# A change to a kernel

A Trainium2 kernel in raw Bass. Each change is traced through the code before it is run; then its result is given, and at the end why.

## The inputs

From the reference program:

~~~python
kernel_name = 'mk_gnn_resnorm_d1_gnn_r8_7d9113'
_drawn_inputs = setup_inputs
def setup_inputs(seed: int=0):
    np.random.seed(seed)
    _w = jnp.asarray
    def _rec_inputs():
        import jax
        import jax.numpy as jnp
        _gk = jax.random.key(seed)
        x = -0.000202 + 1 * jax.random.normal(jax.random.fold_in(_gk, 1), (6250, 128), jnp.float32)
        src = jax.random.randint(jax.random.fold_in(_gk, 2), (100000,), 0, 6250, jnp.int32)
        dst = jax.random.randint(jax.random.fold_in(_gk, 3), (100000,), 0, 6250, jnp.int32)
        _o = jnp.argsort(dst, stable=True)
        src = src[_o]
        dst = dst[_o]
        edge_attr_10 = 0.000254407 + 0.99978 * jax.random.normal(jax.random.fold_in(_gk, 11), (100000, 10), jnp.float32)
        return (x, src, dst, edge_attr_10)
    x, src, dst, edge_attr_10 = _rec_inputs()
    def _L0_gnn_setup():
        import jax, jax.numpy as jnp
        import numpy as np
        N_NODES = 6250
        N_EDGES = 100000
        NODE_DIM = 128
        EDGE_DIM = 10
        IN_DIM = 2 * NODE_DIM + EDGE_DIM
        BN_EPS = 1e-05
        key = jax.random.key(seed)
        ks = jax.random.split(key, 8)
        h = jax.random.normal(ks[0], (N_NODES, NODE_DIM), dtype=jnp.float32)
        edge_index = jax.random.randint(ks[1], (2, N_EDGES), 0, N_NODES, dtype=jnp.int64)
        edge_feat = jax.random.normal(ks[2], (N_EDGES, EDGE_DIM), dtype=jnp.float32)
        scale = 1.0 / np.sqrt(IN_DIM)
        gate_w = jax.random.normal(ks[3], (IN_DIM, NODE_DIM), dtype=jnp.float32) * scale
        gate_b = jax.random.normal(ks[4], (NODE_DIM,), dtype=jnp.float32) * scale
        cand_w = jax.random.normal(ks[5], (IN_DIM, NODE_DIM), dtype=jnp.float32) * scale
        cand_b = jax.random.normal(ks[6], (NODE_DIM,), dtype=jnp.float32) * scale
        bn_gamma = jnp.ones((NODE_DIM,), dtype=jnp.float32)
        bn_beta = jnp.zeros((NODE_DIM,), dtype=jnp.float32)
        return {'h': h, 'edge_index': edge_index, 'edge_feat': edge_feat, 'gate_w': gate_w, 'gate_b': gate_b, 'cand_w': cand_w, 'cand_b': cand_b, 'bn_gamma': bn_gamma, 'bn_beta': bn_beta}
    _L0_gnn_all = _L0_gnn_setup()
    _L0_gnn_in = {k: v for k, v in _L0_gnn_all.items() if k in ('gate_w', 'gate_b', 'cand_w', 'cand_b', 'bn_gamma', 'bn_beta')}
    del _L0_gnn_all
    return {'x': x, 'src': src, 'dst': dst, 'edge_attr_10': edge_attr_10, 'L0_gnn_gate_w': _L0_gnn_in['gate_w'], 'L0_gnn_gate_b': _L0_gnn_in['gate_b'], 'L0_gnn_cand_w': _L0_gnn_in['cand_w'], 'L0_gnn_cand_b': _L0_gnn_in['cand_b'], 'L0_gnn_bn_gamma': _L0_gnn_in['bn_gamma'], 'L0_gnn_bn_beta': _L0_gnn_in['bn_beta']}
def setup_inputs(seed=0):
    import zlib
    import numpy as np
    out = dict(_drawn_inputs(seed))
    spreads = {'L0_gnn_bn_gamma': (1.0, 0.2), 'L0_gnn_bn_beta': (0.0, 0.1)}
    factors = {'L0_gnn_gate_b': 8.0, 'L0_gnn_cand_b': 8.0}
    for name, (base, spread) in spreads.items():
        noise = np.random.default_rng([zlib.crc32(name.encode()), seed]).standard_normal(out[name].shape)
        drawn = base * np.exp(spread * noise) if base else spread * noise
        out[name] = jnp.asarray(drawn.astype(out[name].dtype))
    for name, factor in factors.items():
        out[name] = (out[name] * factor).astype(out[name].dtype)
    return out
~~~

## The kernel

This version passes the check below. Parts that the changes do not touch are left out, as marked.

~~~python
from contextlib import ExitStack
import concourse.bass as bass
from concourse import mybir
P = 128
ALU = mybir.AluOpType
ACT = mybir.ActivationFunctionType
F32 = mybir.dt.float32
BF16 = mybir.dt.bfloat16
I32 = mybir.dt.int32
U32 = mybir.dt.uint32
AX_X = mybir.AxisListType.X
BN_EPS = 1e-5
LN_EPS = 1e-5
def gnn_kernel(nc, x, src, dst, edge_attr, gate_w, gate_b, cand_w, cand_b, gamma, beta, out):
    N, D = x.shape
    E, A = edge_attr.shape
    D2 = 2 * D
    NB = -(-N // P)
    LAST = N - (NB - 1) * P
    assert D == P and NB % 2 == 1 and NB % 7 == 0
    CH = 17
    EP = -(-E // (P * 2 * CH)) * 2 * CH
    TAIL = E - (P - 1) * EP
    assert 0 < TAIL <= EP
    STAGES = EP // CH
    STAGES1 = 8
    COLS = [(0, STAGES1 * CH), (STAGES1 * CH, EP)]
    EARLY = NB - (STAGES - STAGES1)
    assert STAGES % 2 == 0 and STAGES1 % 2 == 0 and EARLY >= 4
    K = 6 * A
    LO = K // 2
    DST = LO + 1
    REC = DST + 1
    KB = K + 3
    G = 4
    RING = 4
    OHR = 8
    tiles = (E + NB * (P - 1)) // P
    GROUPS = -(-tiles // (G * OHR)) * OHR
    T = GROUPS * G
    ITERS = GROUPS // OHR
    GROWS = G * P
    SPARE = T * P
    assert EP - TAIL <= P
    GH = G.bit_length() - 1
    FILL = 8
    FROWS = T // FILL
    NCH = 7
    CB = NB // NCH
    CW = CB * D
    PE_BLOCKS = 16
    PE_SQUARES = 24
    LN_LAG = 5
    ACT_OUT = 5
    with ExitStack() as ctx:
        def sb(name, shape, dt=F32):
            return ctx.enter_context(nc.sbuf_tensor(name, shape, dt))
        def psum(name, shape, dt=F32):
            return ctx.enter_context(nc.psum_tensor(name, shape, dt))
        def sem(name):
            return ctx.enter_context(nc.semaphore(name))
        records = nc.dram_tensor("records", [SPARE + GROWS * P // G, REC], F32, kind="Internal").ap()
        dst_table = nc.dram_tensor("dst_table", [NB * P, D2], F32, kind="Internal").ap()
        ident = sb("ident", [P, P])
        below = sb("below", [P, P])
        upto = sb("upto", [P, P])
        ones = sb("ones", [P, P])
        node_iota = sb("node_iota", [P, P])
        tile_iota = sb("tile_iota", [NB, T])
        w_src = sb("w_src", [P, D2])
        w_dst = sb("w_dst", [P, D2])
        w_edge = sb("w_edge", [A + 1, D2])
        w_parts = sb("w_parts", [A + 1, 3, D2], BF16)
        w_stack = sb("w_stack", [KB, D2], BF16)
        ident_bf = sb("ident_bf", [P, P], BF16)
        minus_ident = sb("minus_ident", [P, P], BF16)
        gamma_row = sb("gamma_row", [1, D2])
        gb = sb("gb", [P, D2])
        ranking = sb("ranking", [P, 7 * EP])
        def rank_buf(k, dt=F32):
            return ranking[:, k * EP:(k + 1) * EP] if dt is F32 else ranking[:, k * EP:(k + 1) * EP].bitcast(dt)
        src_i, dst_i, lo_i, row_i = (rank_buf(k, I32) for k in range(4))
        lo_f, pos, spare = (rank_buf(k) for k in (4, 5, 6))
# ... lines 84 to 92 left out
        tile_block = sb("tile_block", [1, GROUPS, G])
        BITS = (NB - 1).bit_length()
        assert BITS * G <= 24
        packed = sb("packed", [1, GROUPS])
        group_blocks = sb("group_blocks", [1, GROUPS], I32)
        stage = sb("stage", [P, 2, CH, REC])
        stage_row = sb("stage_row", [P, 2, CH], I32)
        x_in = sb("x_in", [P, RING, D])
        x_t = sb("x_t", [P, 2, D])
        src_parts = sb("src_parts", [P, NB * 3 * D2], BF16)
        dst_out = sb("dst_out", [P, RING, D2])
        shared = sb("shared", [P, EP * A])
        attr = shared[:, :].rearrange("p (t a) -> p t a", a=A)
        rec = sb("rec", [P, RING, G, REC])
        assert RING * G * D2 + G * P <= 7 * EP
        hot_t = ranking[:, 7 * EP - G * P:].bitcast(BF16).rearrange("p (b n) -> p b n", b=2)
        dst_rows = ranking[:, 0:RING * G * D2].rearrange("p (r j d) -> p r j d", r=RING, j=G)
        hot = sb("hot", [P, OHR, G * P])
        assert FROWS * REC + 2 * D2 <= OHR * G * P
        fill = hot[:, :, :].rearrange("p u n -> p (u n)")[:, 0:FROWS * REC].rearrange("p (r c) -> p r c", c=REC)
        src_rest = hot[:, :, :].rearrange("p u n -> p (u n)")[:, OHR * G * P - 2 * D2:].rearrange("p (b d) -> p b d", b=2)
        attr_t = sb("attr_t", [KB, 2, G * P], BF16)
        GW = G * D2
        z = shared[:, 0:2 * GW].rearrange("p (s w) -> p s w", s=2)
        neg = shared[:, 2 * GW:4 * GW].rearrange("p (s w) -> p s w", s=2)
        parts = shared[:, 4 * GW:6 * GW].rearrange("p (s w) -> p s w", s=2)
        message = shared[:, 6 * GW:7 * GW].rearrange("p (s w) -> p s w", s=2)
        assert 7 * GW <= EP * A
# ... lines 121 to 125 left out
        BUF = (0, 1, 0, 1, 0, 1, 2)
# ... lines 127 to 140 left out
        z_ps = psum("z_ps", [P, 2, GW])
        hot_ps = psum("hot_ps", [P, G * P])
        attr_ps = psum("attr_ps", [P, G * P])
        sum_ps = psum("sum_ps", [P, 2, G * D])
        def src_ps(b):
            return z_ps[:, b, 0:D2]
        def dst_ps(b):
            return z_ps[:, b, 512:512 + D2]
        def src_part(nb, k):
            return src_parts[:, bass.ds(nb * (3 * D2) + k * D2, D2)]
        S = {}
        def mk(*names):
            for n in names:
                S[n] = sem(n)
            return [S[n] for n in names]
        (src_loaded, dst_loaded, attr_loaded, weights_loaded, consts_ready, gate_turned) = mk(
            "src_loaded", "dst_loaded", "attr_loaded", "weights_loaded", "consts_ready", "gate_turned")
        (cleared, src_split, counted, rows_ready, base_ps, base_step) = mk(
            "cleared", "src_split", "counted", "rows_ready", "base_ps", "base_step")
# ... lines 160 to 162 left out
        x_loaded = [sem(f"x_loaded{i}") for i in range(RING)]
        dst_stored = [sem(f"dst_stored{i}") for i in range(RING)]
        late_x_loaded = [sem(f"late_x_loaded{i}") for i in range(2)]
        late_dst_stored = [sem(f"late_dst_stored{i}") for i in range(2)]
        (x_turned, x_t_ready, maps_done, src_read, dst_read, rest_ready, middle_ready, low_ready) = mk(
            "x_turned", "x_t_ready", "maps_done", "src_read", "dst_read", "rest_ready", "middle_ready", "low_ready")
        (eq_done, scan_done, placed, idents_ready, w_split, w_stacked, attr_ps_ready, parts_staged) = mk(
            "eq_done", "scan_done", "placed", "idents_ready", "w_split", "w_stacked", "attr_ps_ready", "parts_staged")
        rec_loaded = [sem(f"rec_loaded{i}") for i in range(RING)]
        gathered = [sem(f"gathered{i}") for i in range(RING)]
        (hot_ready, turned, hot_t_ready, z_done, z_added, logs_ready, parts_ready, gate_ready,
         message_ready, summed, agg_added) = mk(
            "hot_ready", "turned", "hot_t_ready", "z_done", "z_added", "logs_ready", "parts_ready",
            "gate_ready", "message_ready", "summed", "agg_added")
# ... lines 177 to 191 left out
        def after(eng, semaphore, value):
            if not isinstance(value, int) or value > 0:
                eng.wait_ge(semaphore, value)
        U = OHR
        def steps(eng, lag, step, count=GROUPS, peeled=1):
            for it in range(peeled):
                for u in range(U):
                    step(it * U, u)
            if peeled < count // U:
                with eng.Fori(peeled, count // U) as it:
                    for u in range(U):
                        step(it * U, u)
            for u in range(count % U + lag):
                step(count - count % U, u)
        def live(base, u, lag, count=GROUPS):
            return not isinstance(base, int) or 0 <= base + u - lag < count
        def fills(base, u, lag, inc):
            return base * (inc // RING) + ((u - lag) // RING + 1) * inc
        def blocks_of(engine, g):
            word = nc.values_load(group_blocks[0:1, bass.ds(g, 1)], engines=(engine,), min_val=0, max_val=(1 << BITS * G) - 1,
                                  skip_runtime_bounds_check_because="each block was capped before they were packed")
            return [((word >> (BITS * j)) & ((1 << BITS) - 1)).with_bounds(min_val=0, max_val=NB - 1) for j in range(G)]
        block = ctx.enter_context(nc.Block())
        @block.sync
        def _(sp):
            sp.wait_ge(cleared, 1)
            sp.dma_start(src_i[0:P - 1, :], src[0:(P - 1) * EP].rearrange("(p t) -> p t", t=EP)).then_inc(src_loaded, 16)
            sp.dma_start(src_i[P - 1:P, 0:TAIL], src[(P - 1) * EP:E].rearrange("(p t) -> p t", p=1)).then_inc(src_loaded, 16)
            def load_block(base, u):
                nb, r = base + u, u % RING
                after(sp, x_turned, nb - RING + 1)
                sp.dma_start(x_in[:, r, :], x[bass.ds(nb * P, P), :]).then_inc(x_loaded[r], 16)
            def store_block(base, u):
                nb, r = base + u - 6, (u - 6) % RING
                sp.wait_ge(dst_read, nb + 1)
                sp.dma_start(dst_table[bass.ds(nb * P, P), :], dst_out[:, r, :]).then_inc(dst_stored[r], 16)
            def blocks_step(base, u):
                if live(base, u, 0, EARLY):
                    load_block(base, u)
                if live(base, u, 6, EARLY):
                    store_block(base, u)
                if base == 0 and u == 5:
                    sp.wait_ge(cleared, 4)
                    sp.dma_start(shared[0:P - 1, :], edge_attr[0:(P - 1) * EP, :].rearrange("(p t) a -> p (t a)", t=EP)).then_inc(attr_loaded, 16)
                    sp.dma_start(shared[P - 1:P, 0:TAIL * A], edge_attr[(P - 1) * EP:E, :].rearrange("(p t) a -> p (t a)", p=1)).then_inc(attr_loaded, 16)
                    sp.dma_start(dst_i[0:P - 1, :], dst[0:(P - 1) * EP].rearrange("(p t) -> p t", t=EP)).then_inc(dst_loaded, 16)
                    sp.dma_start(dst_i[P - 1:P, 0:TAIL], dst[(P - 1) * EP:E].rearrange("(p t) -> p t", p=1)).then_inc(dst_loaded, 16)
            steps(sp, 6, blocks_step, EARLY)
            sp.wait_ge(w_split, 5)
            for n, k in enumerate((0, 1, 2, 0, 1, 0)):
                sp.dma_start(w_stack[n * A:(n + 1) * A, :], w_parts[0:A, k, :]).then_inc(w_stacked, 16)
            for k in range(3):
                sp.dma_start(w_stack[K + k:K + k + 1, :], w_parts[A:A + 1, k, :]).then_inc(w_stacked, 16)
            def late_load(i, h, rows=P):
                nb = i * 2 + (EARLY + h)
                sp.wait_ge(x_turned, nb - 1)
                sp.dma_start(x_in[0:rows, h, :], x[bass.ds(nb * P, rows), :]).then_inc(late_x_loaded[h], 16)
            def late_store(i, h):
                nb = i * 2 + (EARLY + h)
                sp.wait_ge(dst_read, nb + 1)
                sp.dma_start(dst_table[bass.ds(nb * P, P), :], dst_out[:, h, :]).then_inc(late_dst_stored[h], 16)
            LATE = (NB - EARLY) // 2
# ... lines 254 to 268 left out
            def load_records(base, u):
                g, r = base + u, u % RING
                after(sp, z_added, g - RING + 1)
                sp.dma_start(rec[:, r, :, :].rearrange("p j c -> p (j c)"),
                             rec_in[bass.ds(g, 1)].rearrange("g p w -> (g p) w")).then_inc(rec_loaded[r], 16)
# ... lines 274 to 287 left out
        def _(pool):
            pool.iota(node_iota[:, :], pattern=[[1, P]], base=0, channel_multiplier=0,
                      allow_small_or_imprecise_dtypes=True).then_inc(consts_ready, 1)
            pool.iota(tile_iota[:, :], pattern=[[1, T]], base=0, channel_multiplier=0,
                      allow_small_or_imprecise_dtypes=True).then_inc(consts_ready, 1)
            pool.iota(pos[:, :], pattern=[[1, EP]], base=SPARE - TAIL, channel_multiplier=0,
                      allow_small_or_imprecise_dtypes=True).then_inc(consts_ready, 1)
            pool.memset(ones[:, :], 1.0).then_inc(consts_ready, 1)
            pool.memset(attr_t[:, :, :], 1.0).then_inc(consts_ready, 1)
            pool.wait_ge(consts_ready, 5)
            pool.affine_select(out=ident[:, :], in_=ones[:, :], compare_op=ALU.is_equal, fill=0.0, base=0,
                               pattern=[[-1, P]], channel_multiplier=1).then_inc(consts_ready, 1)
            pool.affine_select(out=below[:, :], in_=ones[:, :], compare_op=ALU.is_gt, fill=0.0, base=0,
                               pattern=[[1, P]], channel_multiplier=-1).then_inc(consts_ready, 1)
            pool.affine_select(out=upto[:, :], in_=ones[:, :], compare_op=ALU.is_ge, fill=0.0, base=0,
                               pattern=[[1, P]], channel_multiplier=-1).then_inc(consts_ready, 1)
            pool.wait_ge(gate_turned, 3)
            pool.tensor_copy(w_parts[:, 0, :], w_edge[:, :]).then_inc(w_split, 1)
            pool.wait_ge(w_split, 1)
            pool.tensor_tensor(w_edge[:, :], w_edge[:, :], w_parts[:, 0, :], ALU.subtract).then_inc(w_split, 1)
            pool.wait_ge(w_split, 2)
            pool.tensor_copy(w_parts[:, 1, :], w_edge[:, :]).then_inc(w_split, 1)
            pool.wait_ge(w_split, 3)
            pool.tensor_tensor(w_edge[:, :], w_edge[:, :], w_parts[:, 1, :], ALU.subtract).then_inc(w_split, 1)
            pool.wait_ge(w_split, 4)
            pool.tensor_copy(w_parts[:, 2, :], w_edge[:, :]).then_inc(w_split, 1)
            def split_table(base, u):
                s = base + u
                if live(base, u, 2, EARLY):
                    pool.wait_ge(src_read, s - 1)
                    pool.tensor_tensor(src_rest[:, u % 2, :], src_rest[:, u % 2, :], src_part(s - 2, 0), ALU.subtract).then_inc(rest_ready, 1)
                if live(base, u, 3, EARLY):
                    pool.wait_ge(middle_ready, s - 2)
                    pool.tensor_tensor(src_part(s - 3, 2), src_rest[:, (u - 3) % 2, :], src_part(s - 3, 1), ALU.subtract).then_inc(low_ready, 1)
            steps(pool, 3, split_table, EARLY)
            pool.wait_ge(filled, 16 * FILL)
            with pool.Fori(0, STAGES // 2) as i:
                for h in range(2):
                    pool.wait_ge(parts_staged, i * 6 + (h * 3 + 3))
                    pool.sem_inc(taken_up, 1)
                    for c in range(CH):
                        pool.indirect_dma_start(
                            out=records, out_offset=bass.IndirectOffsetOnAxis(ap=stage_row[:, h, c:c + 1], axis=0),
                            in_=stage[:, h, c, :], in_offset=None).then_inc(scattered[h], 16)
            def gather(g, r, it):
                pool.wait_ge(rec_loaded[r], it)
                pool.sem_inc(taken_up, 1)
                for j in range(G):
                    pool.indirect_dma_start(
                        out=dst_rows[:, r, j, :], out_offset=None, in_=dst_table,
                        in_offset=bass.IndirectOffsetOnAxis(ap=rec[:, r, j, DST:DST + 1].bitcast(I32), axis=0),
                    ).then_inc(gathered[r], 16)
# ... lines 340 to 346 left out
            def chunk(a, c):
                return a[:, c * CW:(c + 1) * CW]
            def node_scales(c):
                nodes = slice(c * CB, (c + 1) * CB)
                pool.wait_ge(mv_ready, 2 * c + 2)
                pool.wait_ge(f_rstd, 2 * c + 2)
                newton_step(pool, nc.gpsimd, node_rstd[:, nodes], node_var[:, nodes], node_newton[:, nodes], node_newton_done, 4 * c)
                pool.tensor_tensor(node_shift[:, nodes], node_mv[:, nodes, 0], node_rstd[:, nodes], ALU.mult).then_inc(node_product, 1)
                pool.wait_ge(node_product, c + 1)
                pool.tensor_scalar(node_shift[:, nodes], node_shift[:, nodes], -1.0, None, ALU.mult).then_inc(f_shift, 1)
            pool.wait_ge(xs_loaded, 32)
            pool.wait_ge(gb_ready, 1)
            for c in range(NCH):
                pool.tensor_tensor(chunk(x_beta, c).rearrange("p (b d) -> p b d", d=D), chunk(xs, c).rearrange("p (b d) -> p b d", d=D),
                                   gb[:, D:D2].unsqueeze(1).to_broadcast([P, CB, D]), ALU.add).then_inc(x_beta_ready, 1)
            for c in range(NCH):
                pool.wait_ge(f_log, c + 1)
# ... lines 364 to 369 left out
        def _(act):
            for k, (w, b) in enumerate(((gate_w, gate_b), (cand_w, cand_b))):
                cols = slice(k * D, (k + 1) * D)
                act.dma_start(w_src[:, cols], w[0:D, :]).then_inc(weights_loaded, 16)
                act.dma_start(w_dst[:, cols], w[D:2 * D, :]).then_inc(weights_loaded, 16)
                act.dma_start(w_edge[0:A, cols], w[2 * D:2 * D + A, :]).then_inc(weights_loaded, 16)
                act.dma_start(w_edge[A:A + 1, cols], b.rearrange("(a d) -> a d", a=1)).then_inc(weights_loaded, 16)
            act.dma_start(gamma_row[:, 0:D], gamma.rearrange("(a d) -> a d", a=1)).then_inc(weights_loaded, 16)
            act.dma_start(gamma_row[:, D:D2], beta.rearrange("(a d) -> a d", a=1)).then_inc(weights_loaded, 16)
            act.wait_ge(weights_loaded, 160)
            for w in (w_src, w_dst, w_edge):
                nc.scalar.activation(w[:, 0:D], w[:, 0:D], ACT.Copy, scale=-1.0).then_inc(gate_turned, 1)
            act.wait_ge(cleared, 3)
            rec_fill = records[0:SPARE, :].rearrange("(i p r) c -> i p (r c)", p=P, r=FROWS)
            for i in range(FILL):
                act.dma_start(rec_fill[i], fill[:, :, :].rearrange("p r c -> p (r c)")).then_inc(filled, 16)
            def evacuate(base, u):
                s = base + u
                if live(base, u, 0, EARLY):
                    b = u % 2
                    act.wait_ge(x_turned, s + 1)
                    after(act, maps_done, s - 1)
                    nc.scalar.copy(x_t[:, b, :], sum_ps[:, b, 0:P]).then_inc(x_t_ready, 1)
                if live(base, u, 2, EARLY):
                    nb, b, r = s - 2, u % 2, (u - 2) % RING
                    act.wait_ge(maps_done, s - 1)
                    after(act, low_ready, s - 3)
                    nc.scalar.copy(src_rest[:, b, :], src_ps(b))
                    nc.scalar.copy(src_part(nb, 0), src_ps(b)).then_inc(src_read, 1)
                    if live(base, u, 2 + RING, EARLY + RING):
                        act.wait_ge(dst_stored[r], fills(base, u, 2 + RING, 16))
                    nc.scalar.copy(dst_out[:, r, :], dst_ps(b)).then_inc(dst_read, 1)
                if live(base, u, 3, EARLY):
                    act.wait_ge(rest_ready, s - 2)
                    nc.scalar.copy(src_part(s - 3, 1), src_rest[:, (u - 3) % 2, :]).then_inc(middle_ready, 1)
            steps(act, 3, evacuate, EARLY)
            act.wait_ge(dst_loaded, 32)
            stage_bf = stage[:, :, :, :].bitcast(BF16)
            def stage_columns(t0, h, i):
                after(act, scattered[h], i * (16 * CH))
                cols = bass.ds(t0, CH)
                def part(first, copies, value):
                    act.wait_ge(attr_ps_ready, value)
                    nc.scalar.copy(stage_bf[:, h, :, first * A:(first + copies) * A].rearrange("p t (k a) -> p t k a", a=A),
                                   (attr_ps, hot_ps)[h][:, 0:CH * A].rearrange("p (t a) -> p t a", a=A).unsqueeze(2)
                                   .to_broadcast([P, CH, copies, A])).then_inc(parts_staged, 1)
                part(0, 3, i * 6 + (3 * h + 1))
                nc.scalar.copy(stage[:, h, :, LO:LO + 1].rearrange("p t c -> p (t c)"), lo_f[:, cols])
                nc.scalar.copy(stage[:, h, :, DST:DST + 1].bitcast(I32).rearrange("p t c -> p (t c)"), dst_i[:, cols])
                nc.scalar.copy(stage_row[:, h, :], row_i[:, cols])
                part(3, 2, i * 6 + (3 * h + 2))
                part(5, 1, i * 6 + (3 * h + 3))
            def late_block(i, h, rows=P):
                nb = i * 2 + (EARLY - STAGES1 + h)
                act.wait_ge(x_turned, nb + 1)
                act.wait_ge(maps_done, nb)
                nc.scalar.copy(x_t[:, h, 0:rows], sum_ps[:, h, 0:rows]).then_inc(x_t_ready, 1)
                act.wait_ge(maps_done, nb + 1)
                act.wait_ge(low_ready, nb)
                nc.scalar.copy(src_rest[:, h, :], src_ps(h))
                nc.scalar.copy(src_part(nb, 0), src_ps(h)).then_inc(src_read, 1)
                after(act, late_dst_stored[h], i * 16 - STAGES1 // 2 * 16)
                nc.scalar.copy(dst_out[:, h, :], dst_ps(h)).then_inc(dst_read, 1)
                act.wait_ge(rest_ready, nb + 1)
                nc.scalar.copy(src_part(nb, 1), src_rest[:, h, :]).then_inc(middle_ready, 1)
            act.wait_ge(rows_ready, 1)
            for k in range(STAGES1):
# ... lines 437 to 440 left out
            def later_stages(i, last=P):
                for h in range(2):
                    stage_columns(i * (2 * CH) + h * CH, h, i)
                    late_block(i, h, last if h else P)
# ... lines 445 to 449 left out
            def step(base, u):
                s = base + u
                b = (u - 1) % 2
                def log_part(n, to, source, function, **scaling):
                    if live(base, u, 3):
                        act.wait_ge(*((logs_ready, s * 3 + (n - 9)) if n else (z_added, s - 2)))
                        nc.scalar.activation(to[:, b, :], source[:, b, :], function, **scaling).then_inc(logs_ready, 1)
                if live(base, u, 3):
                    after(act, parts_ready, s - 4)
                log_part(0, neg, z, ACT.Abs)
                if live(base, u, 1):
                    act.wait_ge(turned, s)
                    after(act, z_done, s - 2)
                    nc.scalar.copy(hot_t[:, b, :], hot_ps[:, :])
                log_part(1, neg, neg, ACT.Exp, scale=-1.0)
                if live(base, u, 1):
                    nc.scalar.copy(attr_t[0:K, b, :], attr_ps[0:K, :]).then_inc(hot_t_ready, 1)
                log_part(2, neg, neg, ACT.Ln, bias=1.0)
                if live(base, u, 4):
                    b = (u - 4) % 2
                    act.wait_ge(parts_ready, s - 3)
                    gate = parts[:, b, :].rearrange("p (j d) -> p j d", d=D2)[:, :, 0:D]
                    nc.scalar.activation(gate, gate, ACT.Exp, scale=-1.0).then_inc(gate_ready, 1)
# ... lines 473 to 508 left out
        def _(dve):
            v = nc.vector
            v.memset(src_i[96:P, TAIL:EP], NB * P).then_inc(cleared, 1)
            v.memset(dst_i[96:P, TAIL:EP], 0).then_inc(cleared, 1)
            v.memset(fill[:, :, :], 0.0).then_inc(nstep, 1)
            dve.wait_ge(nstep, 1)
            v.memset(fill[:, :, LO:LO + 1], -1.0).then_inc(cleared, 1)
            v.memset(shared[96:P, TAIL * A:EP * A], 0.0).then_inc(cleared, 1)
            dve.wait_ge(src_loaded, 32)
            v.tensor_scalar(row_i[:, :], src_i[:, :], 7, None, ALU.logical_shift_right).then_inc(src_split, 1)
            dve.wait_ge(src_split, 1)
            v.tensor_copy(hi_f[:, :], row_i[:, :]).then_inc(src_split, 1)
            dve.wait_ge(src_split, 2)
            dve.wait_ge(consts_ready, 8)
            def count_seven(b0):
                for k in range(7):
                    b = b0 + k
                    after(dve, counted, b - 1 if k else b)
                    v.tensor_scalar(eqb[:, BUF[k], :], hi_f[:, :], node_iota[:, bass.ds(b, 1)], 0.0, ALU.is_equal, ALU.add,
                                    accum_out=count[:, bass.ds(b, 1)]).then_inc(counted, 1)
# ... lines 529 to 531 left out
            v.tensor_scalar(lo_i[:, :], src_i[:, :], P - 1, None, ALU.bitwise_and).then_inc(src_split, 1)
            v.tensor_copy(ident_bf[:, :], ident[:, :]).then_inc(idents_ready, 1)
            v.tensor_scalar(minus_ident[:, :], ident[:, :], -1.0, None, ALU.mult).then_inc(idents_ready, 1)
            dve.wait_ge(src_split, 3)
            v.tensor_copy(lo_f[:, :], lo_i[:, :]).then_inc(src_split, 1)
            dve.wait_ge(base_ps, 1)
            v.tensor_scalar(total_f[:, :], attr_ps[0:NB, NB:NB + 1], float(P - 1), None, ALU.add).then_inc(base_step, 1)
            dve.wait_ge(base_step, 1)
            v.tensor_copy(total_i[:, :], total_f[:, :]).then_inc(base_step, 1)
# ... lines 541 to 546 left out
            dve.wait_ge(base_ps, 2)
            v.tensor_scalar(first[:, :], attr_ps[:, 256:256 + NB], float(P), -1.0, ALU.mult, ALU.add).then_inc(base_step, 1)
            v.tensor_copy(block_end[:, :], attr_ps[0:NB, 256 + NB:257 + NB]).then_inc(base_step, 1)
            dve.wait_ge(base_step, 7)
# ... lines 551 to 555 left out
                def equal(b, k):
                    v.tensor_scalar(eq[:, k, t0:t1], hi_f[:, t0:t1], node_iota[:, bass.ds(b, 1)], None,
                                    ALU.is_equal).then_inc(eq_done, 1)
# ... lines 559 to 611 left out
            def step(base, u):
                s = base + u
                if live(base, u, 7):
                    at = blocks_of(mybir.EngineType.DVE, s - 7)
                def add_sum(j):
                    if live(base, u, 7):
                        if j == 0:
                            dve.wait_ge(summed, s - 6)
                        else:
                            dve.wait_ge(agg_added, (s - 7) * G + j)
                        part = agg[:, bass.ds(at[j] * D, D)]
                        v.tensor_tensor(part, part, sum_ps[:, (u - 7) % 2, j * D:(j + 1) * D], ALU.add).then_inc(agg_added, 1)
                if live(base, u, 3):
                    r, b = (u - 3) % RING, (u - 3) % 2
                    dve.wait_ge(gathered[r], fills(base, u, 3, 16 * G))
                    dve.wait_ge(z_done, s - 2)
                    after(dve, parts_ready, s - 4)
                    v.tensor_tensor(z[:, b, :], z_ps[:, b, :], dst_rows[:, r, :, :].rearrange("p j d -> p (j d)"),
                                    ALU.add).then_inc(z_added, 1)
                if live(base, u, 7):
                    after(dve, agg_added, (s - 7) * G)
                add_sum(0)
                if live(base, u, 0):
                    r = u % RING
                    dve.wait_ge(rec_loaded[r], fills(base, u, 0, 16))
                    after(dve, summed, s - OHR + 1)
                    v.tensor_tensor(hot[:, u, :].rearrange("p (j n) -> p j n", n=P),
                                    node_iota[:, :].unsqueeze(1).to_broadcast([P, G, P]),
                                    rec[:, r, :, LO:LO + 1].to_broadcast([P, G, P]), ALU.is_equal).then_inc(hot_ready, 1)
                add_sum(1)
                if live(base, u, 4):
                    b = (u - 4) % 2
                    dve.wait_ge(logs_ready, s * 3 - 9)
                    after(dve, message_ready, s - 5)
                    v.scalar_tensor_tensor(out=parts[:, b, :], in0=z[:, b, :], scalar=0.0, in1=neg[:, b, :], op0=ALU.max,
                                           op1=ALU.add).then_inc(parts_ready, 1)
                add_sum(2)
                if live(base, u, 5):
                    b = (u - 5) % 2
                    dve.wait_ge(gate_ready, s - 4)
                    after(dve, summed, s - 6)
                    halves = parts[:, b, :].rearrange("p (j d) -> p j d", d=D2)
                    v.tensor_tensor(message[:, b, :].rearrange("p (j d) -> p j d", d=D), halves[:, :, 0:D],
                                    halves[:, :, D:D2], ALU.mult).then_inc(message_ready, 1)
                add_sum(3)
            steps(dve, 7, step)
            def blocks(a, c):
                return a[:, c * CW:(c + 1) * CW].rearrange("p (b d) -> p b d", d=D)
            def over_blocks(a, b0, b1):
                return a[:, b0 * D:b1 * D].rearrange("p (b d) -> p d b", d=D)
            def every_block(a):
                return a.unsqueeze(1).to_broadcast([P, CB, D])
# ... lines 664 to 716 left out
        def _(pe):
            def tables(base, u):
                s = base + u
                if live(base, u, 0, EARLY):
                    r, b = u % RING, u % 2
                    pe.wait_ge(x_loaded[r], fills(base, u, 0, 16))
                    after(pe, x_t_ready, s - 1)
                    pe.transpose(sum_ps[:, b, 0:P], x_in[:, r, :], ident[:, :]).then_inc(x_turned, 1)
                if live(base, u, 1, EARLY):
                    b = (u - 1) % 2
                    pe.wait_ge(x_t_ready, s)
                    after(pe, src_read, s - 2)
                    after(pe, dst_read, s - 2)
                    pe.matmul(src_ps(b), x_t[:, b, :], w_src[:, :], start=True, stop=True)
                    pe.matmul(dst_ps(b), x_t[:, b, :], w_dst[:, :], start=True, stop=True).then_inc(maps_done, 1)
            def ranks_start():
                pe.wait_ge(counted, NB)
                pe.matmul(attr_ps[:, 0:NB], below[:, :], count[:, :], start=True, stop=True)
                pe.matmul(attr_ps[0:NB, NB:NB + 1], count[:, :], ones[:, 0:1], start=True, stop=True).then_inc(base_ps, 1)
                pe.wait_ge(base_step, 5)
                pe.matmul(attr_ps[:, 256:256 + NB], ones[0:NB, :], tiles_below[:, :], start=True, stop=True)
                pe.matmul(attr_ps[0:NB, 256 + NB:257 + NB], upto[0:NB, 0:NB], block_tiles[:, :], start=True, stop=True).then_inc(base_ps, 1)
            def early_tables(base, u):
                if base == 0 and u == RING:
                    ranks_start()
                tables(base, u)
            pe.wait_ge(consts_ready, 8)
            pe.wait_ge(weights_loaded, 160)
            pe.wait_ge(gate_turned, 3)
            steps(pe, 1, early_tables, EARLY)
            pe.wait_ge(base_step, 9)
            pe.wait_ge(x_t_ready, EARLY)
            for k in range(2):
                mm = pe.matmul(sum_ps[0:1, k, 0:T // 2], ones[0:NB, 0:1], begun[:, k * (T // 2):(k + 1) * (T // 2)],
                               start=True, stop=True)
            mm.then_inc(base_ps, 1)
            stage_bf = stage[:, :, :, :].bitcast(BF16)
            def split_columns(h, i):
                to = (attr_ps, hot_ps)[h][:, 0:CH * A]
                for k in range(3):
                    if k:
                        pe.wait_ge(parts_staged, i * 6 + (h * 3 + k))
                    else:
                        after(pe, parts_staged, i * 6 + (h * 3 - 3))
                    mm = pe.matmul(to, ident[:, :], shared[:, bass.ds(i * (2 * CH * A) + h * CH * A, CH * A)], start=True,
                                   stop=k == 0)
                    for n in range(k):
                        mm = pe.matmul(to, minus_ident[:, :], stage_bf[:, h, :, 3 * n * A:(3 * n + 1) * A], start=False,
                                       stop=n == k - 1)
                    mm.then_inc(attr_ps_ready, 1)
            def late_tables(i, h, rows=P):
                nb = i * 2 + (EARLY - STAGES1 + h)
                pe.wait_ge(late_x_loaded[h], i * 16 - (STAGES1 // 2 - 1) * 16)
                pe.transpose(sum_ps[:, h, 0:rows], x_in[0:rows, h, :], ident[0:rows, 0:rows]).then_inc(x_turned, 1)
                pe.wait_ge(x_t_ready, nb + 1)
                pe.wait_ge(src_read, nb)
                pe.wait_ge(dst_read, nb)
                pe.matmul(src_ps(h), x_t[:, h, :], w_src[:, :], start=True, stop=True)
                pe.matmul(dst_ps(h), x_t[:, h, :], w_dst[:, :], start=True, stop=True).then_inc(maps_done, 1)
            pe.wait_ge(idents_ready, 2)
            pe.wait_ge(attr_loaded, 32)
            for k in range(STAGES1):
                split_columns(k % 2, k // 2)
            pe.wait_ge(tile_blocks_ready, 1)
            pe.matmul(sum_ps[:, 0, 0:D2], ones[0:1, :], gamma_row[:, :], start=True, stop=True).then_inc(gb_ps, 1)
            pe.wait_ge(gb_ready, 1)
            def later_stages(i, last=P):
                for h in range(2):
                    split_columns(h, i)
                    late_tables(i, h, last if h else P)
            with pe.Fori(STAGES1 // 2, STAGES // 2 - 1) as i:
                later_stages(i)
            later_stages(STAGES // 2 - 1, LAST)
            pe.wait_ge(low_ready, NB)
            pe.wait_ge(w_stacked, 144)
            def step(base, u):
                s = base + u
                if live(base, u, 2):
                    at = blocks_of(mybir.EngineType.PE, s - 2)
                if live(base, u, 1):
                    pe.wait_ge(hot_ready, s)
                    after(pe, hot_t_ready, s - 1)
                    for j in range(G):
                        pe.transpose(hot_ps[:, j * P:(j + 1) * P], hot[:, (u - 1) % OHR, j * P:(j + 1) * P], ident[:, :])
                        mm = pe.matmul(attr_ps[0:K, j * P:(j + 1) * P], rec[:, (u - 1) % RING, j, 0:LO].bitcast(BF16), ident_bf[:, :],
                                       start=True, stop=True)
                    mm.then_inc(turned, 1)
                if live(base, u, 2):
                    b = (u - 2) % 2
                    pe.wait_ge(hot_t_ready, s - 1)
                    after(pe, z_added, s - 3)
                    for j in range(G):
                        to = z_ps[:, b, j * D2:(j + 1) * D2]
                        pe.matmul(to, attr_t[:, b, j * P:(j + 1) * P], w_stack[:, :], start=True, stop=False)
                        for k in range(3):
                            mm = pe.matmul(to, hot_t[:, b, j * P:(j + 1) * P],
                                           src_parts[:, bass.ds(at[j] * (3 * D2) + k * D2, D2)], start=False, stop=k == 2)
                    mm.then_inc(z_done, 1)
                if live(base, u, 6):
                    pe.wait_ge(message_ready, s - 5)
                    after(pe, agg_added, (s - 7) * G)
                    o, b = (u - 6) % OHR, (u - 6) % 2
                    for j in range(G):
                        mm = pe.matmul(sum_ps[:, b, j * D:(j + 1) * D], hot[:, o, j * P:(j + 1) * P],
                                       message[:, b, j * D:(j + 1) * D], start=True, stop=True)
                    mm.then_inc(summed, 1)
            steps(pe, 6, step)
            def node_sums(a, blocks, to, chunk_ready=None):
                for c in range(blocks // G):
                    if chunk_ready is not None:
                        pe.wait_ge(chunk_ready, -(-(c + 1) * G // CB))
                    pe.matmul(to, ones[:, :], a[:, c * G * D:(c + 1) * G * D], start=c == 0, stop=False)
            pe.wait_ge(agg_added, T)
            node_sums(agg, PE_BLOCKS, sum_ps[:, 0, :])
            pe.wait_ge(part_sum, 1)
            pe.matmul(sum_ps[:, 0, 0:D], ones[:, :], rstd[:, :], start=False, stop=True).then_inc(col_sum, 1)
            node_sums(sq, PE_SQUARES, sum_ps[:, 1, :], squared)
            pe.wait_ge(squared, NCH)
            pe.matmul(sum_ps[:, 1, 0:D], ones[0:LAST, :], sq[0:LAST, (NB - 1) * D:NB * D], start=False, stop=False)
            pe.wait_ge(part_sq, 1)
            pe.matmul(sum_ps[:, 1, 0:D], ones[:, :], mean[:, :], start=False, stop=True).then_inc(sq_sum, 1)
_INS = ['x', 'src', 'dst', 'edge_attr_10', 'L0_gnn_gate_w', 'L0_gnn_gate_b', 'L0_gnn_cand_w', 'L0_gnn_cand_b',
        'L0_gnn_bn_gamma', 'L0_gnn_bn_beta']
def kernel(**inputs):
# ... lines 841 to 846 left out
    for name in _INS:
        a = _np.ascontiguousarray(inputs[name])
        arrays[f"in_{name}_dram"] = a
        args.append(nc.dram_tensor(f"in_{name}_dram", a.shape, _mybir.dt.from_np(a.dtype), kind="ExternalInput").ap())
    shape = tuple(inputs['x'].shape)
    args.append(nc.dram_tensor("out_0_dram", shape, _mybir.dt.float32, kind="ExternalOutput").ap())
# ... lines 853 to 856 left out
~~~

## The check

Each version is built for the chip and then run in the instruction-level simulator with its race detector on. The run must end, and the outputs must be finite and agree with the reference within bounds. A version can fail by a data race, a semaphore race, a deadlock, NaN or inf, wrong values, a read of memory that it has not written, or a refusal by the build. The simulator fills memory that was never written with NaN and refuses most reads of bytes that still belong to an earlier tile. The race detector takes semaphore waits and drains, with what follows from them, as order. Queue order serves between TensorE's matmuls and transposes, except in the row-tile case below; on another engine it does not order a compute instruction's write after an earlier compute instruction's read, whatever the distance. It also counts as data races, when nothing orders them, two engines on one PSUM bank and 32-partition quadrant, reads included; two matmuls from different row tiles of one tiling mode into one bank and quadrant; and two Pool instructions in which different Q7 cores both read or both write the same 16 partitions, the cores being counted from each operand's start partition. A wait on an engine's compute instruction covers its earlier compute instructions. Most reads of SBUF or PSUM bytes last written under another tensor's name are refused, padding included.

## Change 1, to the kernel above

~~~diff
--- before.py
+++ after.py
@@ -28,10 +28,11 @@
     EARLY = NB - (STAGES - STAGES1)
     assert STAGES % 2 == 0 and STAGES1 % 2 == 0 and EARLY >= 4
     K = 6 * A
-    LO = K // 2
-    DST = LO + 1
-    REC = DST + 1
-    KB = K + 3
+    LO = K
+    KR = K + 4
+    DST = KR // 2 - 1
+    REC = KR // 2
+    assert 2 * KR == P and N < 1 << 14
     G = 4
     RING = 4
     OHR = 8
@@ -69,9 +70,10 @@
         tile_iota = sb("tile_iota", [NB, T])
         w_src = sb("w_src", [P, D2])
         w_dst = sb("w_dst", [P, D2])
-        w_edge = sb("w_edge", [A + 1, D2])
-        w_parts = sb("w_parts", [A + 1, 3, D2], BF16)
-        w_stack = sb("w_stack", [KB, D2], BF16)
+        w_edge = sb("w_edge", [A, D2])
+        bias_row = sb("bias_row", [1, D2])
+        w_parts = sb("w_parts", [A, 3, D2], BF16)
+        w_stack = sb("w_stack", [P, 2, D2], BF16)
         ident_bf = sb("ident_bf", [P, P], BF16)
         minus_ident = sb("minus_ident", [P, P], BF16)
         gamma_row = sb("gamma_row", [1, D2])
@@ -96,6 +98,7 @@
         packed = sb("packed", [1, GROUPS])
         group_blocks = sb("group_blocks", [1, GROUPS], I32)
         stage = sb("stage", [P, 2, CH, REC])
+        stage_bf = stage[:, :, :, :].bitcast(BF16)
         stage_row = sb("stage_row", [P, 2, CH], I32)
         x_in = sb("x_in", [P, RING, D])
         x_t = sb("x_t", [P, 2, D])
@@ -104,6 +107,7 @@
         shared = sb("shared", [P, EP * A])
         attr = shared[:, :].rearrange("p (t a) -> p t a", a=A)
         rec = sb("rec", [P, RING, G, REC])
+        rec_bf = rec[:, :, :, :].bitcast(BF16)
         assert RING * G * D2 + G * P <= 7 * EP
         hot_t = ranking[:, 7 * EP - G * P:].bitcast(BF16).rearrange("p (b n) -> p b n", b=2)
         dst_rows = ranking[:, 0:RING * G * D2].rearrange("p (r j d) -> p r j d", r=RING, j=G)
@@ -111,7 +115,7 @@
         assert FROWS * REC + 2 * D2 <= OHR * G * P
         fill = hot[:, :, :].rearrange("p u n -> p (u n)")[:, 0:FROWS * REC].rearrange("p (r c) -> p r c", c=REC)
         src_rest = hot[:, :, :].rearrange("p u n -> p (u n)")[:, OHR * G * P - 2 * D2:].rearrange("p (b d) -> p b d", b=2)
-        attr_t = sb("attr_t", [KB, 2, G * P], BF16)
+        attr_t = sb("attr_t", [P, 2, G // 2 * P], BF16)
         GW = G * D2
         z = shared[:, 0:2 * GW].rearrange("p (s w) -> p s w", s=2)
         neg = shared[:, 2 * GW:4 * GW].rearrange("p (s w) -> p s w", s=2)
@@ -166,8 +170,8 @@
         late_dst_stored = [sem(f"late_dst_stored{i}") for i in range(2)]
         (x_turned, x_t_ready, maps_done, src_read, dst_read, rest_ready, middle_ready, low_ready) = mk(
             "x_turned", "x_t_ready", "maps_done", "src_read", "dst_read", "rest_ready", "middle_ready", "low_ready")
-        (eq_done, scan_done, placed, idents_ready, w_split, w_stacked, attr_ps_ready, parts_staged) = mk(
-            "eq_done", "scan_done", "placed", "idents_ready", "w_split", "w_stacked", "attr_ps_ready", "parts_staged")
+        (eq_done, scan_done, placed, idents_ready, w_cleared, w_split, w_stacked, attr_ps_ready, parts_staged) = mk(
+            "eq_done", "scan_done", "placed", "idents_ready", "w_cleared", "w_split", "w_stacked", "attr_ps_ready", "parts_staged")
         rec_loaded = [sem(f"rec_loaded{i}") for i in range(RING)]
         gathered = [sem(f"gathered{i}") for i in range(RING)]
         (hot_ready, turned, hot_t_ready, z_done, z_added, logs_ready, parts_ready, gate_ready,
@@ -237,11 +241,11 @@
                     sp.dma_start(dst_i[0:P - 1, :], dst[0:(P - 1) * EP].rearrange("(p t) -> p t", t=EP)).then_inc(dst_loaded, 16)
                     sp.dma_start(dst_i[P - 1:P, 0:TAIL], dst[(P - 1) * EP:E].rearrange("(p t) -> p t", p=1)).then_inc(dst_loaded, 16)
             steps(sp, 6, blocks_step, EARLY)
+            sp.wait_ge(w_cleared, 1)
             sp.wait_ge(w_split, 5)
-            for n, k in enumerate((0, 1, 2, 0, 1, 0)):
-                sp.dma_start(w_stack[n * A:(n + 1) * A, :], w_parts[0:A, k, :]).then_inc(w_stacked, 16)
-            for k in range(3):
-                sp.dma_start(w_stack[K + k:K + k + 1, :], w_parts[A:A + 1, k, :]).then_inc(w_stacked, 16)
+            for h, row in enumerate((0, KR)):
+                for n, k in enumerate((0, 1, 2, 0, 1, 0)):
+                    sp.dma_start(w_stack[row + n * A:row + (n + 1) * A, h, :], w_parts[0:A, k, :]).then_inc(w_stacked, 16)
             def late_load(i, h, rows=P):
                 nb = i * 2 + (EARLY + h)
                 sp.wait_ge(x_turned, nb - 1)
@@ -293,7 +297,8 @@
             pool.iota(pos[:, :], pattern=[[1, EP]], base=SPARE - TAIL, channel_multiplier=0,
                       allow_small_or_imprecise_dtypes=True).then_inc(consts_ready, 1)
             pool.memset(ones[:, :], 1.0).then_inc(consts_ready, 1)
-            pool.memset(attr_t[:, :, :], 1.0).then_inc(consts_ready, 1)
+            pool.memset(stage_bf[:, :, :, LO + 1:LO + 2], 0.0).then_inc(consts_ready, 1)
+            pool.memset(w_stack[:, :, :], 0.0).then_inc(w_cleared, 1)
             pool.wait_ge(consts_ready, 5)
             pool.affine_select(out=ident[:, :], in_=ones[:, :], compare_op=ALU.is_equal, fill=0.0, base=0,
                                pattern=[[-1, P]], channel_multiplier=1).then_inc(consts_ready, 1)
@@ -301,7 +306,7 @@
                                pattern=[[1, P]], channel_multiplier=-1).then_inc(consts_ready, 1)
             pool.affine_select(out=upto[:, :], in_=ones[:, :], compare_op=ALU.is_ge, fill=0.0, base=0,
                                pattern=[[1, P]], channel_multiplier=-1).then_inc(consts_ready, 1)
-            pool.wait_ge(gate_turned, 3)
+            pool.wait_ge(gate_turned, 4)
             pool.tensor_copy(w_parts[:, 0, :], w_edge[:, :]).then_inc(w_split, 1)
             pool.wait_ge(w_split, 1)
             pool.tensor_tensor(w_edge[:, :], w_edge[:, :], w_parts[:, 0, :], ALU.subtract).then_inc(w_split, 1)
@@ -373,11 +378,11 @@
                 act.dma_start(w_src[:, cols], w[0:D, :]).then_inc(weights_loaded, 16)
                 act.dma_start(w_dst[:, cols], w[D:2 * D, :]).then_inc(weights_loaded, 16)
                 act.dma_start(w_edge[0:A, cols], w[2 * D:2 * D + A, :]).then_inc(weights_loaded, 16)
-                act.dma_start(w_edge[A:A + 1, cols], b.rearrange("(a d) -> a d", a=1)).then_inc(weights_loaded, 16)
+                act.dma_start(bias_row[:, cols], b.rearrange("(a d) -> a d", a=1)).then_inc(weights_loaded, 16)
             act.dma_start(gamma_row[:, 0:D], gamma.rearrange("(a d) -> a d", a=1)).then_inc(weights_loaded, 16)
             act.dma_start(gamma_row[:, D:D2], beta.rearrange("(a d) -> a d", a=1)).then_inc(weights_loaded, 16)
             act.wait_ge(weights_loaded, 160)
-            for w in (w_src, w_dst, w_edge):
+            for w in (w_src, w_dst, w_edge, bias_row):
                 nc.scalar.activation(w[:, 0:D], w[:, 0:D], ACT.Copy, scale=-1.0).then_inc(gate_turned, 1)
             act.wait_ge(cleared, 3)
             rec_fill = records[0:SPARE, :].rearrange("(i p r) c -> i p (r c)", p=P, r=FROWS)
@@ -404,7 +409,6 @@
                     nc.scalar.copy(src_part(s - 3, 1), src_rest[:, (u - 3) % 2, :]).then_inc(middle_ready, 1)
             steps(act, 3, evacuate, EARLY)
             act.wait_ge(dst_loaded, 32)
-            stage_bf = stage[:, :, :, :].bitcast(BF16)
             def stage_columns(t0, h, i):
                 after(act, scattered[h], i * (16 * CH))
                 cols = bass.ds(t0, CH)
@@ -414,7 +418,7 @@
                                    (attr_ps, hot_ps)[h][:, 0:CH * A].rearrange("p (t a) -> p t a", a=A).unsqueeze(2)
                                    .to_broadcast([P, CH, copies, A])).then_inc(parts_staged, 1)
                 part(0, 3, i * 6 + (3 * h + 1))
-                nc.scalar.copy(stage[:, h, :, LO:LO + 1].rearrange("p t c -> p (t c)"), lo_f[:, cols])
+                nc.scalar.copy(stage_bf[:, h, :, LO:LO + 1].rearrange("p t c -> p (t c)"), lo_f[:, cols])
                 nc.scalar.copy(stage[:, h, :, DST:DST + 1].bitcast(I32).rearrange("p t c -> p (t c)"), dst_i[:, cols])
                 nc.scalar.copy(stage_row[:, h, :], row_i[:, cols])
                 part(3, 2, i * 6 + (3 * h + 2))
@@ -463,7 +467,7 @@
                     nc.scalar.copy(hot_t[:, b, :], hot_ps[:, :])
                 log_part(1, neg, neg, ACT.Exp, scale=-1.0)
                 if live(base, u, 1):
-                    nc.scalar.copy(attr_t[0:K, b, :], attr_ps[0:K, :]).then_inc(hot_t_ready, 1)
+                    nc.scalar.copy(attr_t[:, b, :], attr_ps[:, 0:G // 2 * P]).then_inc(hot_t_ready, 1)
                 log_part(2, neg, neg, ACT.Ln, bias=1.0)
                 if live(base, u, 4):
                     b = (u - 4) % 2
@@ -512,7 +516,7 @@
             v.memset(dst_i[96:P, TAIL:EP], 0).then_inc(cleared, 1)
             v.memset(fill[:, :, :], 0.0).then_inc(nstep, 1)
             dve.wait_ge(nstep, 1)
-            v.memset(fill[:, :, LO:LO + 1], -1.0).then_inc(cleared, 1)
+            v.memset(fill.bitcast(BF16)[:, :, LO:LO + 1], -1.0).then_inc(cleared, 1)
             v.memset(shared[96:P, TAIL * A:EP * A], 0.0).then_inc(cleared, 1)
             dve.wait_ge(src_loaded, 32)
             v.tensor_scalar(row_i[:, :], src_i[:, :], 7, None, ALU.logical_shift_right).then_inc(src_split, 1)
@@ -637,7 +641,7 @@
                     after(dve, summed, s - OHR + 1)
                     v.tensor_tensor(hot[:, u, :].rearrange("p (j n) -> p j n", n=P),
                                     node_iota[:, :].unsqueeze(1).to_broadcast([P, G, P]),
-                                    rec[:, r, :, LO:LO + 1].to_broadcast([P, G, P]), ALU.is_equal).then_inc(hot_ready, 1)
+                                    rec_bf[:, r, :, LO:LO + 1].to_broadcast([P, G, P]), ALU.is_equal).then_inc(hot_ready, 1)
                 add_sum(1)
                 if live(base, u, 4):
                     b = (u - 4) % 2
@@ -727,7 +731,8 @@
                     pe.wait_ge(x_t_ready, s)
                     after(pe, src_read, s - 2)
                     after(pe, dst_read, s - 2)
-                    pe.matmul(src_ps(b), x_t[:, b, :], w_src[:, :], start=True, stop=True)
+                    pe.matmul(src_ps(b), x_t[:, b, :], w_src[:, :], start=True, stop=False)
+                    pe.matmul(src_ps(b), ones[0:1, :], bias_row[:, :], start=False, stop=True)
                     pe.matmul(dst_ps(b), x_t[:, b, :], w_dst[:, :], start=True, stop=True).then_inc(maps_done, 1)
             def ranks_start():
                 pe.wait_ge(counted, NB)
@@ -742,7 +747,7 @@
                 tables(base, u)
             pe.wait_ge(consts_ready, 8)
             pe.wait_ge(weights_loaded, 160)
-            pe.wait_ge(gate_turned, 3)
+            pe.wait_ge(gate_turned, 4)
             steps(pe, 1, early_tables, EARLY)
             pe.wait_ge(base_step, 9)
             pe.wait_ge(x_t_ready, EARLY)
@@ -750,7 +755,6 @@
                 mm = pe.matmul(sum_ps[0:1, k, 0:T // 2], ones[0:NB, 0:1], begun[:, k * (T // 2):(k + 1) * (T // 2)],
                                start=True, stop=True)
             mm.then_inc(base_ps, 1)
-            stage_bf = stage[:, :, :, :].bitcast(BF16)
             def split_columns(h, i):
                 to = (attr_ps, hot_ps)[h][:, 0:CH * A]
                 for k in range(3):
@@ -771,7 +775,8 @@
                 pe.wait_ge(x_t_ready, nb + 1)
                 pe.wait_ge(src_read, nb)
                 pe.wait_ge(dst_read, nb)
-                pe.matmul(src_ps(h), x_t[:, h, :], w_src[:, :], start=True, stop=True)
+                pe.matmul(src_ps(h), x_t[:, h, :], w_src[:, :], start=True, stop=False)
+                pe.matmul(src_ps(h), ones[0:1, :], bias_row[:, :], start=False, stop=True)
                 pe.matmul(dst_ps(h), x_t[:, h, :], w_dst[:, :], start=True, stop=True).then_inc(maps_done, 1)
             pe.wait_ge(idents_ready, 2)
             pe.wait_ge(attr_loaded, 32)
@@ -788,7 +793,7 @@
                 later_stages(i)
             later_stages(STAGES // 2 - 1, LAST)
             pe.wait_ge(low_ready, NB)
-            pe.wait_ge(w_stacked, 144)
+            pe.wait_ge(w_stacked, 192)
             def step(base, u):
                 s = base + u
                 if live(base, u, 2):
@@ -798,7 +803,8 @@
                     after(pe, hot_t_ready, s - 1)
                     for j in range(G):
                         pe.transpose(hot_ps[:, j * P:(j + 1) * P], hot[:, (u - 1) % OHR, j * P:(j + 1) * P], ident[:, :])
-                        mm = pe.matmul(attr_ps[0:K, j * P:(j + 1) * P], rec[:, (u - 1) % RING, j, 0:LO].bitcast(BF16), ident_bf[:, :],
+                    for k in range(G // 2):
+                        mm = pe.matmul(attr_ps[:, k * P:(k + 1) * P], rec_bf[:, (u - 1) % RING, 2 * k:2 * k + 2, :].rearrange("p j v -> p (j v)"), ident_bf[:, :],
                                        start=True, stop=True)
                     mm.then_inc(turned, 1)
                 if live(base, u, 2):
@@ -807,7 +813,7 @@
                     after(pe, z_added, s - 3)
                     for j in range(G):
                         to = z_ps[:, b, j * D2:(j + 1) * D2]
-                        pe.matmul(to, attr_t[:, b, j * P:(j + 1) * P], w_stack[:, :], start=True, stop=False)
+                        pe.matmul(to, attr_t[:, b, j // 2 * P:(j // 2 + 1) * P], w_stack[:, j % 2, :], start=True, stop=False)
                         for k in range(3):
                             mm = pe.matmul(to, hot_t[:, b, j * P:(j + 1) * P],
                                            src_parts[:, bass.ds(at[j] * (3 * D2) + k * D2, D2)], start=False, stop=k == 2)
~~~

### Trace

1. Hunks, in order.
   - Constants: LO=60 (a bf16 index), KR=64, DST=31, REC=32, KB gone, one assert of two conditions.
   - `w_edge` and `w_parts` shrink to 10 partitions. `bias_row` [1,256] is new. `w_stack` becomes [128,2,256] bf16.
   - `stage_bf` and `rec_bf` become views at the top. `attr_t` becomes [128,2,256] bf16. Semaphore `w_cleared` is new.
   - SP: twelve `w_stack` DMAs behind `w_cleared`.
   - Pool: the memset of `attr_t` is replaced by one of `stage_bf` element 61, plus one of `w_stack`. The `gate_turned` wait is 4.
   - ACT: bias DMAs go to `bias_row`, four negations, lo staged as bf16, one 256-column copy out of `attr_ps`.
   - DVE: the fill marker and the compare operand are bf16.
   - PE: a bias matmul follows each source map, `gate_turned` is 4, `w_stacked` is 192, records turn in pairs, and the `w_stack` product is indexed by j%2.

2. Sizes. A=10, K=60, 2*64=128 and 6250<16384, so the assert holds. The old K//2+2 also gave REC=32 and DST=31, so record rows in DRAM keep their width of 128 B. EP=782, TAIL=686, STAGES=46, EARLY=11, NB=49, LAST=106. tiles=829, GROUPS=208, T=832, FROWS=104. The fill view needs 104*32+512=3840 of 4096 elements, so its assert holds.

3. Is every one of the 64 bf16 elements of a staged record written? `part(0,3)` writes 0..29, `part(3,2)` 30..49 and `part(5,1)` 50..59. The lo copy writes 60, the Pool memset 61, and the int32 copy at `DST` 62..63. Lo lies in 0..127, exact in bf16. The scatter that reads element 61 is issued by Pool after `pool.wait_ge(consts_ready, 5)`, whose five increments are three iotas and the memsets of `ones` and `stage_bf`. With three affine selects the total is still 8, matching the waits for 8 on DVE and PE.

4. Fill rows. `v.memset(fill[:, :, :], 0.0)` is followed by `dve.wait_ge(nstep, 1)`, then -1.0 goes to bf16 element 60. Element 61 stays 0. The view is 32 contiguous floats a row, so the bitcast gives 64 elements at row step 64. It is the third `cleared` increment, and ACT waits for 3 before the fill DMAs. The tensor name stays `hot`.

5. Can the turned record carry NaN into a product? Elements 62 and 63 are halves of dst. The low half is at most 6249=0x1869, a small finite bf16; the high half is 0. An infinity or NaN pattern needs 0x7F80 or more. Padding dst is 0 by the DVE memset, and fill rows hold 0 and -1. The identity matmul therefore sums finite values only.

6. Pair turn. For k=0 the stationary operand is `rec_bf[:, slot, 0:2, :]`, with j step 64 and v contiguous, merging to 128 columns. The output is 128 partitions by 128 columns: rows 0..63 are tile 0, rows 64..127 tile 1. k=1 fills columns 128..255. ACT copies 256 columns to `attr_t[:, b, :]`, exactly its width. For j=3, `j // 2 * P`=128 and `w_stack[:, 1, :]` has weights in rows 64..123, which are tile 3's attributes. For j=0 the weights are rows 0..59 of half 0. The other rows meet zeros, and step 5 makes those terms zero.

7. `w_stack`. DMAs: rows n*10 in half 0 and 64+n*10 in half 1, order 0,1,2,0,1,0, unchanged against the copies 0,0,0,1,1,2. Twelve times 16 is 192. Does the memset overtake them? `sp.wait_ge(w_cleared, 1)` stands before the first, and PE gets there through `w_stacked` 192, so the cleared rows are ordered as well.

8. Bias. `bias_row` replaces two DMAs one for one, so `weights_loaded` stays at 160. ACT waits for it, negates columns 0..127 of four tensors, and PE waits for `gate_turned` 4. Its other half is covered by PE's own wait for 160. `ones` is covered by `consts_ready` 8. Pool's split waits 4 as well; `w_edge` on 10 partitions is complete by then.

9. Bias arithmetic. src_ps(b) is 256 fp32 columns of one bank; dst_ps sits at float 512, the next bank. The first matmul starts, the second has start=False on the same partitions and columns, hence adds. The dst map's start clears only the other bank. The table splits into three bf16 parts holding x*w+bias, and each real edge's one-hot picks one row, so bias enters once. Fill rows have lo=-1, an all-zero one-hot and no message contribution. Padded edges go to spare records.

10. Do the K=1 and K=128 matmuls into one bank form a row-tile conflict? That check concerns different row tiles of one tiling mode. A one-row operand starting at partition 0 and a full-height one are not two such tiles; the old kernel mixed heights 63 and 128 in one z group. The Trainium skill's PSUM page says matmul writes land in issue order. `late_tables` has the same pair; for the last block the stale columns of `x_t` reach only rows past 106, which no edge selects.

11. Waits around the turn. PE waits `hot_ready` s, then `hot_t_ready` s-1; `turned` is on the last pair matmul and covers the four transposes. At s=1 the second wait is skipped; at s=100 it is 99; the last trip, s=208, waits 207. ACT waits `turned` s and `z_done` s-2 before both copies, so slot b is free. Rec reuse stays behind `z_added`, which follows `turned`. `hot_ps` and `attr_ps` are separate banks, no longer interleaved, with no wait lost.

12. Compare operand. `rec_bf[:, r, :, 60:61]` is [128,4,1], element step 64, broadcast against fp32 iota. The DVE computes in fp32, so 0..127 match exactly and -1 never does. Both operands start at partition 0. Every new Pool operand also starts at partition 0.

13. The removed `attr_t` memset supplied ones to rows 60..62. ACT now writes all 128 partitions before `hot_t_ready`. Space per partition: `w_stack` +512 B, `bias_row` +1024 B, `attr_t` -1024 B, net +512 B. Some allocations are unprinted, so the total cannot be formed.

14. Forecast. No fault was found. The riskiest new access is the pair turn reading dst bits as bf16, closed by `N < 1 << 14` and by the zero rows from `pool.memset(w_stack[:, :, :], 0.0)`. Remaining doubt: the small SBUF growth and the K=1 accumulation. The version should pass.

Verdict before the run: it passes the check (chance of passing: 87 in 100).

### Result

The version passed the check.

## Why change 1 passed

A near version failed with a data race:

~~~text
PsumBankConflict: PSUM bank conflict (core 0): PE WRITE(z_ps) and the earlier PE WRITE(z_ps) both use PSUM bank 0, partitions 0-31, and nothing orders them: the earlier instruction is PE instruction #492 and engine PE is only synchronized with PE instructions through #485. PSUM collision: two Tensor Engine matmuls from different row tiles (stationary operands at SBUF partitions 0 and 64, tiling mode 64x128) write the same PSUM bank quadrant (partitions 0-127 and 0-127) without ordering. The PE array runs different row tiles of one tiling mode concurrently; on trn2 this is NRT error 1004 (PSUM_COLLISION) at 4 or more fp32 columns per matmul and silently wrong sums at 1-2 columns.
[cut]
~~~

From that version to this one:

~~~diff
--- before.py
+++ after.py
@@ -74,5 +74,5 @@
         bias_row = sb("bias_row", [1, D2])
         w_parts = sb("w_parts", [A, 3, D2], BF16)
-        w_stack = sb("w_stack", [P, D2], BF16)
+        w_stack = sb("w_stack", [P, 2, D2], BF16)
         ident_bf = sb("ident_bf", [P, P], BF16)
         minus_ident = sb("minus_ident", [P, P], BF16)
@@ -244,7 +244,7 @@
             sp.wait_ge(w_cleared, 1)
             sp.wait_ge(w_split, 5)
-            for row in (0, KR):
+            for h, row in enumerate((0, KR)):
                 for n, k in enumerate((0, 1, 2, 0, 1, 0)):
-                    sp.dma_start(w_stack[row + n * A:row + (n + 1) * A, :], w_parts[0:A, k, :]).then_inc(w_stacked, 16)
+                    sp.dma_start(w_stack[row + n * A:row + (n + 1) * A, h, :], w_parts[0:A, k, :]).then_inc(w_stacked, 16)
             def late_load(i, h, rows=P):
                 nb = i * 2 + (EARLY + h)
@@ -299,5 +299,5 @@
             pool.memset(ones[:, :], 1.0).then_inc(consts_ready, 1)
             pool.memset(stage_bf[:, :, :, LO + 1:LO + 2], 0.0).then_inc(consts_ready, 1)
-            pool.memset(w_stack[:, :], 0.0).then_inc(w_cleared, 1)
+            pool.memset(w_stack[:, :, :], 0.0).then_inc(w_cleared, 1)
             pool.wait_ge(consts_ready, 5)
             pool.affine_select(out=ident[:, :], in_=ones[:, :], compare_op=ALU.is_equal, fill=0.0, base=0,
@@ -814,6 +814,5 @@
                     for j in range(G):
                         to = z_ps[:, b, j * D2:(j + 1) * D2]
-                        rows = slice(j % 2 * KR, (j % 2 + 1) * KR)
-                        pe.matmul(to, attr_t[rows, b, j // 2 * P:(j // 2 + 1) * P], w_stack[rows, :], start=True, stop=False)
+                        pe.matmul(to, attr_t[:, b, j // 2 * P:(j // 2 + 1) * P], w_stack[:, j % 2, :], start=True, stop=False)
                         for k in range(3):
                             mm = pe.matmul(to, hot_t[:, b, j * P:(j + 1) * P],
~~~

The weak place is the attribute product in `z_ps`. A turned record pair stacks tile 2k in rows 0..63 and tile 2k+1 in rows 64..127. The passing line contracts all 128 rows: `attr_t[:, b, j // 2 * P:(j // 2 + 1) * P]` against `w_stack[:, j % 2, :]`. Half 0 holds weights only in rows 0..59 and half 1 only in rows 64..123. `pool.memset(w_stack[:, :, :], 0.0)` clears the rest, so the partner tile and the lo and dst rows contribute finite value times zero.

The near version sliced both operands with `rows = slice(j % 2 * KR, (j % 2 + 1) * KR)`, so stationary operands started at partitions 0 and 64, in mode 64x128. For slot 0, j=0 and j=1 write columns 0..255 and 256..511 of `z_ps`, both in bank 0; these are likely the reported pair. Disjoint columns do not help.

The deciding rule is in the message and in the Trainium skill's PSUM page: different row tiles of one tiling mode may not write one bank and quadrant unordered. Full-height operands give one row tile, where queue order between matmuls serves. Before the change, `attr_t` with KB=63 rows always started at partition 0.

The trace in hindsight. The forecast was right. Step 6 decided the values: it shows that full-height operands with zeroed rows give the right product. It never asked why the product is not cut at rows 0 and 64, where the near version failed; step 10 raised the row-tile rule only for the K=1 bias matmul, and its claim that heights 1 and 128 "are not two such tiles" was a reading of the rule. The result settles that doubt for the checker, and also the doubt about space, whose total step 13 could not form from the printed allocations. Chip behaviour of the K=1 accumulation: not run.

To carry over. When a change packs two small contractions into one 128-row operand, check the start partition of each matmul's stationary operand: halves at 0 and 64 in one tiling mode that write one PSUM bank and quadrant unordered collide, while full height stays in one row tile, and with zeroed weight rows the product is right provided the unused data rows are finite.
